# A change to a kernel

A Trainium2 kernel in Tile for eight cores. Each change is traced through the code before it is run; then its result is given, and at the end why.

## The inputs

From the reference program:

~~~python
kernel_name = 'mk_adaln_d1_jaxref_r8_2682d9'
_drawn_inputs = setup_float32
def setup_float32(seed: int=0):
    np.random.seed(seed)
    _w = jnp.asarray
    def _L0_attn_setup():
        import jax, jax.numpy as jnp
        import numpy as np
        DIM_IN, DIM_K, DIM_V, NH = (128, 128, 128, 16)
        DK, DV = (DIM_K // NH, DIM_V // NH)
        key = jax.random.key(0)
        kx, kq, kk, kv = jax.random.split(key, 4)
        x = jax.random.normal(kx, (4, 256, DIM_IN), dtype=jnp.float32)
        Wq = jax.random.normal(kq, (DIM_K, DIM_IN), dtype=jnp.float32) / np.sqrt(DIM_IN)
        Wk = jax.random.normal(kk, (DK, DIM_IN), dtype=jnp.float32) / np.sqrt(DIM_IN)
        Wv = jax.random.normal(kv, (DV, DIM_IN), dtype=jnp.float32) / np.sqrt(DIM_IN)
        return {'x': x, 'Wq': Wq, 'Wk': Wk, 'Wv': Wv}
    _L0_attn_in = _L0_attn_setup()
    def _L0_ffn_setup():
        import jax, jax.numpy as jnp
        import numpy as np
        TOP_K = 2
        key = jax.random.key(0)
        ks = jax.random.split(key, 6)
        B, T, H, E, F = (2, 256, 128, 8, 512)
        s = 0.02
        return {'hidden_states': jax.random.normal(ks[0], (B, T, H), dtype=jnp.float32), 'router_w': jax.random.normal(ks[1], (E, H), dtype=jnp.float32) * s, 'w1': jax.random.normal(ks[2], (E, F, H), dtype=jnp.float32) * s, 'b1': jax.random.normal(ks[3], (E, F), dtype=jnp.float32) * s, 'w2': jax.random.normal(ks[4], (E, H, F), dtype=jnp.float32) * s, 'b2': jax.random.normal(ks[5], (E, H), dtype=jnp.float32) * s}
    _L0_ffn_in = _L0_ffn_setup()
    _L0_c = _w((lambda *s: np.random.randn(*s).astype(np.float32) * 0.05)(8, 128))
    _L0_wmod = _w((lambda *s: np.random.randn(*s).astype(np.float32) * 0.05)(128, 6 * 128) * 128 ** (-0.5))
    _d = {'L0_attn_x': _L0_attn_in['x'], 'L0_attn_Wq': _L0_attn_in['Wq'], 'L0_attn_Wk': _L0_attn_in['Wk'], 'L0_attn_Wv': _L0_attn_in['Wv'], 'L0_ffn_router_w': _L0_ffn_in['router_w'], 'L0_ffn_w1': _L0_ffn_in['w1'], 'L0_ffn_b1': _L0_ffn_in['b1'], 'L0_ffn_w2': _L0_ffn_in['w2'], 'L0_ffn_b2': _L0_ffn_in['b2'], 'L0_c': _L0_c, 'L0_wmod': _L0_wmod}
    _x0 = _d['L0_attn_x']
    _d['L0_attn_x'] = jax.random.normal(jax.random.fold_in(jax.random.key(0), 1), (8, 512, 128), dtype=_x0.dtype)
    del _x0
    return _d
def setup_float32(seed=0):
    import zlib
    import numpy as np
    out = dict(_drawn_inputs(seed))
    spreads = {}
    factors = {'L0_ffn_router_w': 6.366,
     'L0_ffn_w1': 6.052,
     'L0_ffn_b1': 8.0,
     'L0_ffn_w2': 5.951,
     'L0_ffn_b2': 8.0}
    for name, (base, spread) in spreads.items():
        noise = np.random.default_rng([zlib.crc32(name.encode()), seed]).standard_normal(out[name].shape)
        drawn = base * np.exp(spread * noise) if base else spread * noise
        out[name] = jnp.asarray(drawn.astype(out[name].dtype))
    for name, factor in factors.items():
        out[name] = (out[name] * factor).astype(out[name].dtype)
    return out
def setup_inputs():
    return {k: jnp.asarray(v).astype(jnp.bfloat16) for k, v in setup_float32(0).items()}
~~~

## The kernel

This version passes the check below.

~~~python
import dataclasses
from concourse import mybir
import concourse.bass as bass
from concourse.masks import make_identity
AF = mybir.ActivationFunctionType
ALU = mybir.AluOpType
BF = mybir.dt.bfloat16
F32 = mybir.dt.float32
I32 = mybir.dt.int32
U32 = mybir.dt.uint32
SCALE = 8.0 ** -0.5
EPS = 1e-5
def input_shard_spec():
    cores = ("core_a", "core_b", "hbm")
    return {"L0_attn_x": (cores, None, None), "L0_c": (cores, None)}
def kernel(tc, ins, outs):
    nc = tc.nc
    out = outs[0]
    with (
        tc.tile_pool(name="const", bufs=1) as cp,
        tc.tile_pool(name="work", bufs=1) as wp,
        tc.tile_pool(name="pp", bufs=6) as pp,
        tc.tile_pool(name="ps_sc", bufs=3, space=bass.MemoryType.PSUM) as ps_sc,
        tc.tile_pool(name="ps_av", bufs=1, space=bass.MemoryType.PSUM) as ps_av,
        tc.tile_pool(name="ps_mm", bufs=1, space=bass.MemoryType.PSUM) as ps_mm,
    ):
        def mm_tile():
            return ps_mm.tile([128, 512], F32, name="mm")
        def av_tile():
            return ps_av.tile([128, 512], F32, name="av")
        def sc_tile():
            return ps_sc.tile([128, 1024], F32, name="sc")
        def body():
            nc.scalar.preload_act_table_set("natural_log_exp_and_others")
            xt = cp.tile([128, 4, 128], BF, name="xt")
            nc.sync.dma_start(out=xt[:], in_=ins["L0_attn_x"][0].rearrange("(p t) d -> p t d", t=4))
            c_col = cp.tile([128, 1], BF, name="c_col")
            nc.sync.dma_start(out=c_col[:], in_=ins["L0_c"][0:1, :].rearrange("o p -> p o"))
            wmod = cp.tile([128, 768], BF, name="wmod")
            nc.sync.dma_start(out=wmod[:], in_=ins["L0_wmod"][:, :])
            wkv = cp.tile([16, 128], BF, name="wkv")
            nc.sync.dma_start(out=wkv[0:8, :], in_=ins["L0_attn_Wk"][:, :])
            wq = cp.tile([128, 128], BF, name="wq")
            nc.sync.dma_start(out=wq[:], in_=ins["L0_attn_Wq"][:, :])
            nc.sync.dma_start(out=wkv[8:16, :], in_=ins["L0_attn_Wv"][:, :])
            rw = cp.tile([8, 128], BF, name="rw")
            nc.sync.dma_start(out=rw[:], in_=ins["L0_ffn_router_w"][:, :])
            b2n = cp.tile([8, 128], BF, name="b2n")
            nc.sync.dma_start(out=b2n[:], in_=ins["L0_ffn_b2"][:, :])
            w1t0 = cp.tile([128, 8, 512], BF, name="w1t0")
            w2t0 = cp.tile([128, 4, 8, 128], BF, name="w2t0")
            b1z = cp.tile([128, 8, 512], BF, name="b1z")
            ident = cp.tile([128, 128], BF, name="ident")
            make_identity(nc, ident[:])
            wqT = cp.tile([128, 152], BF, name="wqT")
            nc.gpsimd.memset(wqT[:, 128:152], 0.0)
            wkT = cp.tile([128, 128], BF, name="wkT")
            nc.gpsimd.memset(wkT[:], 0.0)
            vz = cp.tile([128, 4, 48], BF, name="vz")
            nc.gpsimd.memset(vz[:], 0.0)
            nc.gpsimd.memset(vz[:, :, 24:25], 1.0)
            epsc = cp.tile([128, 1], F32, name="epsc")
            nc.gpsimd.memset(epsc[:], EPS)
            identf = cp.tile([128, 128], F32, name="identf")
            nc.gpsimd.tensor_copy(identf[:], ident[:])
            mhalf = cp.tile([128, 2], F32, name="mhalf")
            nc.gpsimd.memset(mhalf[:], -0.5)
            iot = cp.tile([128, 8], F32, name="iot")
            nc.gpsimd.iota(iot[:], pattern=[[1, 8]], base=0, channel_multiplier=0, allow_small_or_imprecise_dtypes=True)
            pidx = cp.tile([128, 1], I32, name="pidx")
            nc.gpsimd.iota(pidx[:], pattern=[[1, 1]], base=0, channel_multiplier=1)
            econ = cp.tile([128, 128], F32, name="econ")
            nc.gpsimd.affine_select(econ[:], identf[:], pattern=[[0, 128]], compare_op=ALU.not_equal, fill=-1.0, base=-127, channel_multiplier=1)
            nc.gpsimd.memset(econ[:, 127:128], 0.0)
            onesf = cp.tile([128, 128], F32, name="onesf")
            nc.gpsimd.memset(onesf[:], 1.0)
            xn2f = [wp.tile([128, 2, 128], F32, name=f"xn2f{h}") for h in range(2)]
            wb = [wp.tile([128, 2, 128], BF, name=f"wb{h}") for h in range(2)]
            for h in range(2):
                nc.gpsimd.memset(xn2f[h][:, :, 127:128], 1.0)
                nc.gpsimd.memset(wb[h][:], 0.0)
            b2r = cp.tile([128, 128], BF, name="b2r")
            nc.gpsimd.memset(b2r[:], 0.0)
            nc.gpsimd.memset(b1z[:].rearrange("p e f -> p (e f)").bitcast(F32), 0.0)
            wg16 = cp.tile([128, 2, 128], BF, name="wg16")
            for a in range(2):
                base = wmod[:, 256 + 16 * a:256 + 16 * a + 128]
                nc.gpsimd.tensor_copy(
                    wg16[:, a, :].rearrange("p (g h d) -> p g h d", g=4, h=2),
                    dataclasses.replace(base, ap=[base.ap[0], [32, 4], [8, 2], [1, 16]]))
            w1r = ins["L0_ffn_w1"].rearrange("e f z -> (e f) z")
            w1o = w1t0[:].rearrange("p e f -> p (e f)").unsqueeze(1)
            for i in range(2):
                nc.sync.dma_start_transpose(out=w1o[:, :, 2048 * i:2048 * i + 2048], in_=w1r[2048 * i:2048 * i + 2048, :])
            w2r = ins["L0_ffn_w2"].rearrange("e h f -> (e h) f")
            w2o = w2t0[:].rearrange("p t e h -> p t (e h)")
            for i in range(2):
                nc.sync.dma_start_transpose(out=w2o[:, :, 512 * i:512 * i + 512], in_=w2r[512 * i:512 * i + 512, :])
            nc.sync.dma_start(out=b1z[127:128, :, :], in_=ins["L0_ffn_b1"].rearrange("(o e) f -> o e f", o=1))
            mv = wp.tile([128, 4, 2], F32, name="mv1")
            rs1 = wp.tile([128, 4], F32, name="rs1")
            lnv = wp.tile([128, 4], F32, name="lnv")
            def ln1_stats(a):
                for t in (2 * a, 2 * a + 1):
                    st = wp.tile([128, 6], F32, name=f"st1{t}")
                    nc.vector.bn_stats(st[:], xt[:, t, :])
                    nc.vector.bn_aggr(mv[:, t, :], st[:])
                s = slice(2 * a, 2 * a + 2)
                nc.scalar.activation(lnv[:, s], mv[:, s, 1], AF.Ln, bias=epsc[:])
                nc.scalar.activation(rs1[:, s], lnv[:, s], AF.Exp, scale=-0.5)
            ln1_stats(0)
            nc_ = wp.tile([128, 1], F32, name="nc_")
            nc.vector.tensor_scalar(nc_[:], c_col[:], -1.0, 80.0, op0=ALU.mult, op1=ALU.min)
            ec = wp.tile([128, 1], F32, name="ec")
            nc.scalar.activation(ec[:], nc_[:], AF.Exp)
            ec1 = wp.tile([128, 1], F32, name="ec1")
            nc.vector.tensor_scalar(ec1[:], ec[:], 1.0, None, op0=ALU.add)
            rc = wp.tile([128, 1], F32, name="rc")
            nc.vector.reciprocal(rc[:], ec1[:])
            sc = wp.tile([128, 1], BF, name="sc")
            nc.vector.tensor_tensor(sc[:], rc[:], c_col[:], op=ALU.mult)
            pw = av_tile()
            pwb = pw[:].bitcast(BF)
            nc.tensor.transpose(pwb[:, 128:144], wkv[:], ident[0:16, 0:16])
            nc.tensor.transpose(pwb[:, 0:128], wq[:], ident[:])
            wvT = cp.tile([128, 8], BF, name="wvT")
            nc.scalar.copy(
                wkT[:].rearrange("p (g d) -> p g d", g=4)[:, :, 0:8],
                pwb[:, 128:136].unsqueeze(1).to_broadcast([128, 4, 8]),
            )
            nc.scalar.copy(wqT[:, 0:128], pwb[:, 0:128])
            nc.scalar.copy(wvT[:], pwb[:, 136:144])
            pm = mm_tile()
            for i in range(2):
                nc.tensor.matmul(pm[:, i:i + 1], lhsT=wmod[:, 128 * i:128 * i + 128], rhs=sc[:], start=True, stop=True)
            sa = cp.tile([128, 1], F32, name="sa")
            ca1 = cp.tile([128, 1], F32, name="ca1")
            nc.vector.tensor_scalar(ca1[:], pm[:, 1:2], 1.0, None, op0=ALU.add)
            nc.vector.tensor_copy(sa[:], pm[:, 0:1])
            xn = wp.tile([128, 4, 128], BF, name="xn")
            hT = wp.tile([128, 512], BF, name="hT")
            def ln1_apply(a):
                pt = sc_tile()
                ptb = pt[:].bitcast(BF)
                for k in range(2):
                    t = 2 * a + k
                    nc.vector.tensor_scalar(xn[:, t, :], xt[:, t, :], mv[:, t, 0:1], rs1[:, t:t + 1], op0=ALU.subtract, op1=ALU.mult)
                    nc.tensor.transpose(ptb[:, 128 * k:128 * k + 128], xn[:, t, :], ident[:])
                nc.vector.tensor_scalar(hT[:, 256 * a:256 * a + 256], ptb[:, 0:256], ca1[:], sa[:], op0=ALU.mult, op1=ALU.add)
            ln1_apply(0)
            ln1_stats(1)
            kT = wp.tile([128, 512], BF, name="kT")
            qT = [wp.tile([128, 512], BF, name=f"qT{j}") for j in range(4)]
            def proj(o, w, half):
                nc.tensor.matmul(o, lhsT=w, rhs=hT[:, 256 * half:256 * half + 256], start=True, stop=True)
            def wqv(j):
                return wqT[:, 8 * j:8 * j + 128]
            p0 = mm_tile()
            proj(p0[:, 0:256], wkT[:], 0)
            proj(p0[:, 256:512], wqv(0), 0)
            nc.vector.tensor_copy(kT[:, 0:256], p0[:, 0:256])
            nc.scalar.copy(qT[0][:, 0:256], p0[:, 256:512])
            ln1_apply(1)
            pexp = {}
            def scores(u):
                half, j, ktp = u // 8, (u % 8) // 2, u % 2
                tl = [sc_tile(), sc_tile()]
                for k in range(2):
                    kt = 2 * ktp + k
                    for g in range(4):
                        gp, gi = divmod(g, 2)
                        nc.tensor.matmul(
                            tl[gp][:, 512 * gi + 256 * k:512 * gi + 256 * k + 256],
                            lhsT=kT[32 * g:32 * g + 8, 128 * kt:128 * kt + 128],
                            rhs=qT[j][32 * g:32 * g + 8, 256 * half:256 * half + 256],
                            start=True, stop=True,
                        )
                ps = []
                for gp in range(2):
                    p = pp.tile([128, 1024], BF, name="p")
                    nc.scalar.activation(p[:], tl[gp][:], AF.Exp, scale=SCALE)
                    ps.append(p)
                pexp[u] = ps
            def av(u, pav):
                j, ktp = (u % 8) // 2, u % 2
                a, hh = divmod(j, 2)
                ps = pexp.pop(u)
                for k in range(2):
                    kt = 2 * ktp + k
                    for g in range(4):
                        gp, gi = divmod(g, 2)
                        nc.tensor.matmul(
                            pav[32 * g:32 * g + 32, 256 * a:256 * a + 256],
                            lhsT=vz[:, kt, 16 - 16 * hh:48 - 16 * hh],
                            rhs=ps[gp][:, 512 * gi + 256 * k:512 * gi + 256 * k + 256],
                            start=(hh == 0 and kt == 0), stop=(hh == 1 and kt == 3),
                            skip_group_check=True,
                            tile_position=(0, 32 * g),
                        )
            gate16 = cp.tile([128, 2], F32, name="gate16")
            gbc = cp.tile([128, 1], F32, name="gbc")
            cb1 = cp.tile([128, 1], F32, name="cb1")
            sb_ = cp.tile([128, 1], F32, name="sb_")
            qb = cp.tile([128, 128], BF, name="qb")
            qf = cp.tile([128, 128], F32, name="qf")
            dgb = cp.tile([128, 128], F32, name="dgb")
            gbB = cp.tile([128, 128], F32, name="gbB")
            rwT = cp.tile([128, 8], F32, name="rwT")
            rwQ = cp.tile([128, 8], F32, name="rwQ")
            w1T = cp.tile([128, 8, 512], BF, name="w1T")
            w2T = cp.tile([128, 8, 4, 128], BF, name="w2T")
            def t_k1q1():
                p = av_tile()
                proj(p[:, 0:256], wkT[:], 1)
                proj(p[:, 256:512], wqv(1), 0)
                nc.vector.tensor_copy(kT[:, 256:512], p[:, 0:256])
                nc.vector.tensor_copy(qT[1][:, 0:256], p[:, 256:512])
            def t_vq2():
                p = mm_tile()
                for kt in range(4):
                    nc.tensor.matmul(p[:, 8 * kt:8 * kt + 8], lhsT=hT[:, 128 * kt:128 * kt + 128], rhs=wvT[:], start=True, stop=True)
                proj(p[:, 256:512], wqv(2), 0)
                nc.vector.tensor_copy(vz[:, :, 16:24], p[:, 0:32].rearrange("p (k d) -> p k d", k=4))
                nc.vector.tensor_copy(qT[2][:, 0:256], p[:, 256:512])
            def t_q3():
                p = mm_tile()
                proj(p[:, 0:256], wqv(3), 0)
                pb = p[:].bitcast(BF)
                nc.tensor.transpose(pb[:, 512:520], rw[:], ident[0:8, 0:8])
                nc.vector.tensor_copy(qT[3][:, 0:256], p[:, 0:256])
                nc.vector.tensor_copy(rwT[:], pb[:, 512:520])
            def t_mod():
                p = mm_tile()
                for a in range(2):
                    nc.tensor.matmul(p[:, a:a + 1], lhsT=wg16[:, a, :], rhs=sc[:], start=True, stop=True)
                for o, i in ((2, 5), (3, 3), (4, 4)):
                    nc.tensor.matmul(p[:, o:o + 1], lhsT=wmod[:, 128 * i:128 * i + 128], rhs=sc[:], start=True, stop=True)
                md = wp.tile([128, 5], F32, name="md")
                nc.vector.tensor_copy(md[:], p[:, 0:5])
                nc.vector.tensor_scalar(cb1[:], md[:, 4:5], 1.0, None, op0=ALU.add)
                g3 = md[:, 0:3]
                sgn = wp.tile([128, 3], F32, name="sgn")
                nc.vector.tensor_scalar(sgn[:], g3, 0.0, 2.0, op0=ALU.is_ge, op1=ALU.mult)
                ngm = wp.tile([128, 3], F32, name="ngm")
                nc.vector.tensor_scalar(ngm[:], g3, -1.0, 0.25, op0=ALU.mult, op1=ALU.max)
                mag = wp.tile([128, 3], F32, name="mag")
                nc.vector.tensor_tensor(mag[:], g3, ngm[:], op=ALU.max)
                gt = wp.tile([128, 3], F32, name="gt")
                nc.vector.scalar_tensor_tensor(gt[:], sgn[:], -1.0, mag[:], op0=ALU.add, op1=ALU.mult)
                pm8 = wp.tile([128, 1], I32, name="pm8")
                nc.vector.tensor_scalar(pm8[:], pidx[:], 8, None, op0=ALU.bitwise_and)
                msk = wp.tile([128, 1], F32, name="msk")
                nc.vector.tensor_scalar(msk[:], pm8[:], 0, None, op0=ALU.is_equal)
                gm = wp.tile([128, 2], F32, name="gm")
                nc.vector.tensor_scalar(gm[:], gt[:, 0:2], 1.0, msk[:], op0=ALU.subtract, op1=ALU.mult)
                nc.vector.tensor_scalar(gate16[:], gm[:], 1.0, None, op0=ALU.add)
                nc.vector.tensor_copy(gbc[:], gt[:, 2:3])
                nc.vector.tensor_copy(sb_[:], md[:, 3:4])
                nc.vector.tensor_scalar(qf[:], econ[:], cb1[:], None, op0=ALU.mult)
                nc.vector.tensor_copy(qf[:, 127:128], sb_[:])
                nc.vector.tensor_copy(qb[:], qf[:])
                nc.vector.tensor_scalar(dgb[:], identf[:], gbc[:], None, op0=ALU.mult)
            def t_q4(j):
                p = mm_tile()
                proj(p[:, 0:256], wqv(j), 1)
                proj(p[:, 256:512], wqv(j + 1), 1)
                nc.vector.tensor_copy(qT[j][:, 256:512], p[:, 0:256])
                nc.vector.tensor_copy(qT[j + 1][:, 256:512], p[:, 256:512])
            def t_gbrw():
                p = mm_tile()
                nc.tensor.matmul(p[:, 0:128], lhsT=onesf[:], rhs=dgb[:], start=True, stop=True)
                nc.tensor.matmul(p[:, 128:136], lhsT=qf[:], rhs=rwT[:], start=True, stop=True)
                nc.vector.tensor_copy(gbB[:], p[:, 0:128])
                nc.vector.tensor_copy(rwQ[:], p[:, 128:136])
                nc.vector.tensor_tensor(b2r[0:8, :], b2n[:], gbB[0:8, :], op=ALU.mult)
                for e in range(8):
                    nc.gpsimd.tensor_tensor(
                        w2T[:, e, :, :], w2t0[:, :, e, :],
                        gbB[:].unsqueeze(1).to_broadcast([128, 4, 128]), op=ALU.mult)
            def t_w1(e):
                p = mm_tile()
                nc.tensor.matmul(p[:], lhsT=qb[:], rhs=w1t0[:, e, :], start=True, stop=True)
                nc.vector.tensor_tensor(w1T[:, e, :], p[:], b1z[:, e, :], op=ALU.add)
            accS = [wp.tile([128, 2, 256], F32, name=f"accS{h}") for h in range(2)]
            x1 = [wp.tile([128, 2, 128], F32, name=f"x1{h}") for h in range(2)]
            xTb = [wp.tile([128, 256], BF, name=f"xTb{h}") for h in range(2)]
            xTf = [wp.tile([128, 256], F32, name=f"xTf{h}") for h in range(2)]
            acc = [wp.tile([128, 2, 128], F32, name=f"acc{h}") for h in range(2)]
            wts = [wp.tile([128, 2, 8], F32, name=f"wts{h}") for h in range(2)]
            def post_evac(h, pav, a):
                nc.vector.tensor_scalar(accS[h][:, a, :], pav[:, 256 * a:256 * a + 256], gate16[:, a:a + 1], None, op0=ALU.mult)
            def post1(h, pt):
                pv = pt.rearrange("p (t g a q) -> p t g a q", t=2, g=4, a=2)
                for t in range(2):
                    for a in range(2):
                        nc.tensor.transpose(pv[:, t, :, a, :], accS[h][:, a, 128 * t:128 * t + 128], identf[:])
                ph = pt.rearrange("p (s q) -> p s q", q=16)
                rec = wp.tile([128, 32], F32, name=f"rec{h}")
                nc.vector.reciprocal(rec[:].unsqueeze(2), ph[:, :, 8:9])
                at = wp.tile([128, 32, 8], F32, name=f"at{h}")
                nc.vector.tensor_tensor(at[:], ph[:, :, 0:8], rec[:].unsqueeze(2).to_broadcast([128, 32, 8]), op=ALU.mult)
                nc.vector.tensor_tensor(
                    x1[h][:].rearrange("p a b -> p (a b)"), at[:].rearrange("p a b -> p (a b)"),
                    xt[:, 2 * h:2 * h + 2, :].rearrange("p a b -> p (a b)"), op=ALU.add)
                mv2 = wp.tile([128, 2, 2], F32, name=f"mv2{h}")
                for t in range(2):
                    st = wp.tile([128, 6], F32, name=f"st2{h}{t}")
                    nc.vector.bn_stats(st[:], x1[h][:, t, :])
                    nc.vector.bn_aggr(mv2[:, t, :], st[:])
                ve = wp.tile([128, 2], F32, name=f"ve{h}")
                nc.vector.tensor_scalar(ve[:], mv2[:, :, 1], EPS, None, op0=ALU.add)
                rs = wp.tile([128, 2], F32, name=f"rs2{h}")
                nc.gpsimd.tensor_tensor(rs[:], ve[:], mhalf[:], op=ALU.pow)
                for t in range(2):
                    nc.vector.tensor_scalar(xn2f[h][:, t, 0:127], x1[h][:, t, 0:127], mv2[:, t, 0:1], rs[:, t:t + 1], op0=ALU.subtract, op1=ALU.mult)
            def post2(h, pt):
                for t in range(2):
                    nc.tensor.transpose(pt[:, 128 * t:128 * t + 128], xn2f[h][:, t, :], identf[:])
                nc.vector.tensor_copy(xTb[h][:], pt[:, 0:256])
                nc.vector.tensor_copy(xTf[h][:], pt[:, 0:256])
            def post3(h, pt, use_exp):
                for t in range(2):
                    nc.tensor.matmul(pt[:, 8 * t:8 * t + 8], lhsT=xTf[h][:, 128 * t:128 * t + 128], rhs=rwQ[:], start=True, stop=True)
                lg = wp.tile([128, 2, 8], F32, name=f"lg{h}")
                nc.vector.tensor_copy(lg[:].rearrange("p a b -> p (a b)"), pt[:, 0:16])
                mx = wp.tile([128, 2, 8], F32, name=f"mx{h}")
                ix = wp.tile([128, 2, 8], U32, name=f"ix{h}")
                for t in range(2):
                    nc.vector.max_with_indices(mx[:, t, :], ix[:, t, :], lg[:, t, :])
                df = wp.tile([128, 2], F32, name=f"df{h}")
                nc.vector.tensor_tensor(df[:].unsqueeze(2), mx[:, :, 1:2], mx[:, :, 0:1], op=ALU.subtract)
                ixf = wp.tile([128, 2, 8], F32, name=f"ixf{h}")
                nc.vector.tensor_copy(ixf[:].rearrange("p a b -> p (a b)"), ix[:].rearrange("p a b -> p (a b)"))
                w01 = wp.tile([128, 2, 2], F32, name=f"w01{h}")
                tw = wp.tile([128, 2], F32, name=f"tw{h}")
                if use_exp:
                    nc.scalar.activation(tw[:], df[:], AF.Exp)
                    e1 = wp.tile([128, 2], F32, name=f"e1{h}")
                    nc.vector.tensor_scalar(e1[:], tw[:], 1.0, None, op0=ALU.add)
                    nc.vector.reciprocal(w01[:, :, 0], e1[:])
                    nc.vector.tensor_tensor(w01[:, :, 1], w01[:, :, 0], tw[:], op=ALU.mult)
                else:
                    nc.scalar.activation(tw[:], df[:], AF.Tanh, scale=0.5)
                    nc.vector.tensor_scalar(w01[:, :, 0], tw[:], -0.5, 0.5, op0=ALU.mult, op1=ALU.add)
                    nc.vector.tensor_scalar(w01[:, :, 1], tw[:], 0.5, 0.5, op0=ALU.mult, op1=ALU.add)
                for t in range(2):
                    w0 = wp.tile([128, 8], F32, name=f"wa_{h}_{t}")
                    nc.vector.tensor_scalar(w0[:], iot[:], ixf[:, t, 0:1], w01[:, t, 0:1], op0=ALU.is_equal, op1=ALU.mult)
                    w1_ = wp.tile([128, 8], F32, name=f"wc_{h}_{t}")
                    nc.vector.tensor_scalar(w1_[:], iot[:], ixf[:, t, 1:2], w01[:, t, 1:2], op0=ALU.is_equal, op1=ALU.mult)
                    nc.vector.tensor_tensor(wts[h][:, t, :], w0[:], w1_[:], op=ALU.add)
                nc.vector.tensor_copy(wb[h][:, :, 0:8], wts[h][:])
            wbT = [wp.tile([128, 256], BF, name=f"wbT{h}") for h in range(2)]
            def post4(h, pt):
                ptb = pt.bitcast(BF)
                for t in range(2):
                    nc.tensor.transpose(ptb[:, 128 * t:128 * t + 128], wb[h][:, t, :], ident[:])
                nc.vector.tensor_copy(wbT[h][:], ptb[:, 0:256])
            def post5(h, pt):
                for t in range(2):
                    nc.tensor.matmul(pt[:, 128 * t:128 * t + 128], lhsT=wbT[h][:, 128 * t:128 * t + 128], rhs=b2r[:], start=True, stop=True)
                nc.vector.tensor_tensor(acc[h][:].rearrange("p a b -> p (a b)"), pt[:, 0:256], x1[h][:].rearrange("p a b -> p (a b)"), op=ALU.add)
            pavs = {}
            misc = {
                1: [t_q3],
                2: [t_mod],
                3: [lambda: t_q4(0)],
                4: [lambda: t_q4(2), lambda: post_evac(0, pavs[0], 0)],
                5: [t_gbrw, lambda: t_w1(0)],
                6: [lambda: t_w1(1)],
                7: [lambda: t_w1(2)],
                8: [lambda: post_evac(0, pavs[0], 1), lambda: t_w1(3)],
                9: [lambda: post1(0, mm_tile()[:])],
                10: [lambda: t_w1(4)],
                11: [lambda: post2(0, mm_tile()[:])],
                12: [lambda: post3(0, mm_tile()[:], True), lambda: post_evac(1, pavs[1], 0)],
                13: [lambda: t_w1(5)],
                14: [lambda: post4(0, mm_tile()[:])],
                15: [lambda: post5(0, mm_tile()[:]), lambda: t_w1(6)],
            }
            scores(0)
            t_k1q1()
            t_vq2()
            for u in range(16):
                if u + 1 < 16:
                    scores(u + 1)
                if u >= 1:
                    h = (u - 1) // 8
                    if h not in pavs:
                        pavs[h] = av_tile()[:]
                    av(u - 1, pavs[h])
                for f in misc.get(u, []):
                    f()
            nc.scalar.preload_act_table_set("gelu_and_others")
            av(15, pavs[1])
            post_evac(1, pavs[1], 1)
            outb = cp.tile([128, 4, 128], BF, name="outb")
            ges = {}
            def moe_a(h, e):
                ph = sc_tile()
                for ft in range(4):
                    nc.tensor.matmul(ph[:, 256 * ft:256 * ft + 256], lhsT=w1T[:, e, 128 * ft:128 * ft + 128], rhs=xTb[h][:], start=True, stop=True)
                g_ = pp.tile([128, 1024], BF, name="p")
                nc.scalar.activation(g_[:], ph[:], AF.Gelu)
                ges[(h, e)] = g_
            def moe_b(h, e):
                g_ = ges.pop((h, e))
                po = (mm_tile() if e % 2 == 0 else av_tile())[:]
                for t in range(2):
                    for ft in range(4):
                        nc.tensor.matmul(po[:, 128 * t:128 * t + 128], lhsT=g_[:, 256 * ft + 128 * t:256 * ft + 128 * t + 128], rhs=w2T[:, e, ft, :], start=(ft == 0), stop=(ft == 3))
                for t in range(2):
                    dst = outb[:, 2 * h + t, :] if e == 7 else acc[h][:, t, :]
                    nc.vector.scalar_tensor_tensor(dst, po[:, 128 * t:128 * t + 128], wts[h][:, t, e:e + 1], acc[h][:, t, :], op0=ALU.mult, op1=ALU.add)
            seq = [(h, e) for h in range(2) for e in range(8)]
            post_tasks = {
                0: [lambda: post1(1, sc_tile()[:, 0:512])],
                1: [lambda: t_w1(7)],
                3: [lambda: post2(1, sc_tile()[:, 0:512])],
                4: [lambda: post3(1, sc_tile()[:, 0:512], False)],
                6: [lambda: post4(1, sc_tile()[:, 0:512])],
                7: [lambda: post5(1, sc_tile()[:, 0:512])],
            }
            moe_a(*seq[0])
            for i, s in enumerate(seq):
                if i + 1 < len(seq):
                    moe_a(*seq[i + 1])
                for f in post_tasks.get(i, []):
                    f()
                moe_b(*s)
            return outb
        with tc.manual_schedule():
            outb = body()
        every = wp.tile([128, 8, 512], BF, name="every")
        with tc.collective(replica_groups=[list(range(8))], shared_outs=[every[:]], sems=1) as cc:
            (recv,) = cc.sems
            cc.remote_dma_broadcast_einops(every[:], outb[:].rearrange("p a b -> p (a b)"), remote_sem=recv, repeat="R p f -> S p R f")
            cc.wait_inc(recv, 16, acquire=[every[:]])
        nc.sync.dma_start(out=out.rearrange("r (p t) d -> p r (t d)", t=4), in_=every[:])
~~~

## The check

Each version is built for the chip and then run in the instruction-level simulator with its race detector on. The run must end, and the outputs must be finite and agree with the reference within bounds. A version can fail by a data race, a semaphore race, a deadlock, NaN or inf, wrong values, a read of memory that it has not written, or a refusal by the build. The simulator fills memory that was never written with NaN and refuses most reads of bytes that still belong to an earlier tile. Tile gives a tile its slot at its first write; tiles of one tag take their slots in the order in which the code first writes them, while other ready work may be reordered; a deadlock over slots is found when the kernel is built.

## Change 1, to the kernel above

~~~diff
--- before.py
+++ after.py
@@ -209,6 +209,7 @@
             rwQ = cp.tile([128, 8], F32, name="rwQ")
             w1T = cp.tile([128, 8, 512], BF, name="w1T")
             w2T = cp.tile([128, 8, 4, 128], BF, name="w2T")
+            hold = []
             def t_k1q1():
                 p = av_tile()
                 proj(p[:, 0:256], wkT[:], 1)
@@ -224,13 +225,14 @@
                 nc.vector.tensor_copy(qT[2][:, 0:256], p[:, 256:512])
             def t_q3():
                 p = mm_tile()
+                hold.append(p)
                 proj(p[:, 0:256], wqv(3), 0)
                 pb = p[:].bitcast(BF)
                 nc.tensor.transpose(pb[:, 512:520], rw[:], ident[0:8, 0:8])
                 nc.vector.tensor_copy(qT[3][:, 0:256], p[:, 0:256])
                 nc.vector.tensor_copy(rwT[:], pb[:, 512:520])
             def t_mod():
-                p = mm_tile()
+                p = hold.pop()[:, 384:512]
                 for a in range(2):
                     nc.tensor.matmul(p[:, a:a + 1], lhsT=wg16[:, a, :], rhs=sc[:], start=True, stop=True)
                 for o, i in ((2, 5), (3, 3), (4, 4)):
@@ -362,21 +364,21 @@
                 nc.vector.tensor_tensor(acc[h][:].rearrange("p a b -> p (a b)"), pt[:, 0:256], x1[h][:].rearrange("p a b -> p (a b)"), op=ALU.add)
             pavs = {}
             misc = {
-                1: [t_q3],
-                2: [t_mod],
-                3: [lambda: t_q4(0)],
-                4: [lambda: t_q4(2), lambda: post_evac(0, pavs[0], 0)],
-                5: [t_gbrw, lambda: t_w1(0)],
+                1: [t_q3, t_mod],
+                2: [lambda: t_q4(0)],
+                3: [lambda: t_q4(2)],
+                4: [t_gbrw],
+                5: [lambda: t_w1(0)],
                 6: [lambda: t_w1(1)],
                 7: [lambda: t_w1(2)],
-                8: [lambda: post_evac(0, pavs[0], 1), lambda: t_w1(3)],
+                8: [lambda: post_evac(0, pavs[0], 0), lambda: post_evac(0, pavs[0], 1), lambda: t_w1(3)],
                 9: [lambda: post1(0, mm_tile()[:])],
                 10: [lambda: t_w1(4)],
-                11: [lambda: post2(0, mm_tile()[:])],
-                12: [lambda: post3(0, mm_tile()[:], True), lambda: post_evac(1, pavs[1], 0)],
-                13: [lambda: t_w1(5)],
-                14: [lambda: post4(0, mm_tile()[:])],
-                15: [lambda: post5(0, mm_tile()[:]), lambda: t_w1(6)],
+                11: [lambda: t_w1(5)],
+                12: [lambda: post2(0, mm_tile()[:])],
+                13: [lambda: post3(0, mm_tile()[:], True)],
+                14: [lambda: t_w1(6)],
+                15: [lambda: post4(0, mm_tile()[:])],
             }
             scores(0)
             t_k1q1()
@@ -393,6 +395,7 @@
                     f()
             nc.scalar.preload_act_table_set("gelu_and_others")
             av(15, pavs[1])
+            post_evac(1, pavs[1], 0)
             post_evac(1, pavs[1], 1)
             outb = cp.tile([128, 4, 128], BF, name="outb")
             ges = {}
@@ -415,21 +418,23 @@
             seq = [(h, e) for h in range(2) for e in range(8)]
             post_tasks = {
                 0: [lambda: post1(1, sc_tile()[:, 0:512])],
-                1: [lambda: t_w1(7)],
                 3: [lambda: post2(1, sc_tile()[:, 0:512])],
-                4: [lambda: post3(1, sc_tile()[:, 0:512], False)],
-                6: [lambda: post4(1, sc_tile()[:, 0:512])],
-                7: [lambda: post5(1, sc_tile()[:, 0:512])],
+                5: [lambda: post3(1, sc_tile()[:, 0:512], False)],
+                7: [lambda: post4(1, sc_tile()[:, 0:512])],
+                8: [lambda: post5(1, sc_tile()[:, 0:512])],
             }
             moe_a(*seq[0])
+            t_w1(7)
+            moe_a(*seq[1])
+            post5(0, av_tile()[:])
             for i, s in enumerate(seq):
-                if i + 1 < len(seq):
+                if 2 <= i + 1 < len(seq):
                     moe_a(*seq[i + 1])
+                moe_b(*s)
                 for f in post_tasks.get(i, []):
                     f()
-                moe_b(*s)
             return outb
-        with tc.manual_schedule():
+        with tc.manual_schedule(engines={mybir.EngineType.PE, mybir.EngineType.Activation}):
             outb = body()
         every = wp.tile([128, 8, 512], BF, name="every")
         with tc.collective(replica_groups=[list(range(8))], shared_outs=[every[:]], sems=1) as cc:
~~~

### Trace

1. The diff, in order.
 - `hold = []`: a Python list, no memory.
 - `t_q3` appends its `mm` tile. `t_mod` pops it and works in columns 384:512 instead of taking a new `mm` tile.
 - `misc`: `t_mod` joins `t_q3` at u=1. `t_q4`, `t_gbrw` and `t_w1` shift, both `post_evac(0, ...)` sit at u=8, `post2(0)`/`post3(0)`/`post4(0)` move to 12/13/15, and `post5(0)` leaves the table, as does `post_evac(1, pavs[1], 0)`.
 - After `av(15)`: `post_evac(1, pavs[1], 0)` is added. It touches `accS[1]`.
 - `post_tasks`: `t_w1(7)` leaves. `post3(1)`, `post4(1)`, `post5(1)` move from 4, 6, 7 to 5, 7, 8.
 - Prologue: `moe_a(0,0)`, `t_w1(7)`, `moe_a(0,1)`, `post5(0, av_tile()[:])`.
 - Loop: `moe_a` is guarded by `2 <= i + 1`, and `moe_b(*s)` now precedes the post tasks.
 - `manual_schedule` names only PE and Activation.

2. PSUM total. `sc` is 1024 fp32 = 4096 bytes = 2 banks, times 3 slots = 6. `av` is 1 bank and `mm` is 1. The sum stays 8 of 8, as no pool changed.

3. Do the shared columns in the `t_q3` tile overlap? `proj(p[:, 0:256], ...)` takes fp32 columns 0 to 255. `pb[:, 512:520]` is bf16, which is fp32 columns 256 to 259. `t_mod` takes 384 to 388. These are disjoint. Each `t_mod` matmul has `start=True, stop=True`. The Trainium skill's page on PSUM says that such a start clears bits over the whole bank and quadrants but leaves data, so Q3 and the router transpose remain readable. No later matmul adds onto them. The DVE reads in `t_q3` and PE writes in `t_mod` share a bank of one tile, and the dependency tracking serializes same-bank pairs of two engines within a tensor. The next `mm` tile is `t_q4(0)` at u=2, whose first write follows the `md` copy. `hold` has exactly one entry when popped, because `[t_q3, t_mod]` runs left to right.

4. Are the moved setup products written before use? `t_mod` (u=1) writes `qf`, `qb`, `dgb`, `gate16`, `cb1`. `t_gbrw` (u=4) reads `dgb`, `qf` and the `rwT` of u=1. `t_w1(0)` (u=5) reads `qb`. `post_evac(0, ...)` (u=8) reads `gate16`. For Q halves, u=7 calls `scores(8)`, half 1, j=0, needing `qT[0][:, 256:512]` from `t_q4(0)` at u=2; j=2 needs u=3. All come earlier.

5. Does delaying `post_evac(0, pavs[0], 0)` to u=8 lose the a=0 half? `av(0)` to `av(3)` build columns 0:256 and `av(4)` starts columns 256:512, clearing bits of the quadrant. By the PSUM page only bits clear, and no a=0 matmul follows `av(3)`. `av(7)` runs at u=8 before the evacuations, since `av(u - 1, ...)` precedes the `misc` loop. `pavs[1]` is first written by `av(8)` at u=9 and waits for both reads on the single `av` slot. For half 1, both evacuations come after `av(15)`, and `post1(1)` at i=0 reads `accS[1]` afterwards.

6. Half-0 post chain: `post1` u=9, `post2` u=12, `post3` u=13, `post4` u=15, then `post5(0)` after the loop on a new `av` tile. PE order there: `av(15)`, `moe_a(0,0)`, `t_w1(7)`, `moe_a(0,1)`, `post5(0)`. The `av` slot needs `post_evac(1, ..., 0)` and `(1, ..., 1)`, DVE instructions that need only `av` results and `gate16`. Nothing in them waits on a later PE instruction, so no cycle forms. `t_w1(7)` on `mm` follows `post4(0)`'s copy. `post5(0)` writes `acc[0]`; `moe_b(0,0)` at i=0 then reads it. That order is right for h=0.

7. Weights for experts: `t_w1` 0 to 3 at u=5 to 8, 4 at u=10, 5 at 11, 6 at 14, 7 in the prologue. `moe_a(0,7)` is issued at i=6. No expert reads unwritten `w1T`. `sc` slots: in trip i=0, `moe_a(*seq[1])` is already out, the guard `2 <= 1` is false, `moe_b(0,0)` runs, then `post1(1)` takes `sc`. Three slots rotate, each freed by a GELU or DVE read that depends on earlier PE work. `p` tiles: at most two GELU results wait, of six slots.

8. Half-1 chain against the loop. `seq[8]` is (1,0).
 - i=0: `post1(1)`. i=3: `post2(1)` writes `xTb[1]`. i=5: `post3(1)` writes `wts[1]`.
 - i=7: `moe_a(*seq[8])` reads `xTb[1]`, written at i=3. Then `moe_b(0,7)`, then `post4(1)` writes `wbT[1]`.
 - i=8: `moe_a(*seq[9])`, then `moe_b(1,0)`, then `post5(1)`.
 Question: who writes `acc[1]` before `moe_b(1,0)`? That call has e=0, so `dst` is `acc[h][:, t, :]`, and it issues `scalar_tensor_tensor(dst, po..., wts[h]..., acc[h][:, t, :], ...)`, reading `acc[1]`.

9. Writers of `acc[1]`: `post5(1)`, whose line is `nc.vector.tensor_tensor(acc[h][:]..., pt[:, 0:256], x1[h]..., op=ALU.add)`, and `moe_b(1, e)` itself. There is no memset of `acc`; its allocation line only calls `wp.tile`. `post5(1)` now stands in `post_tasks[8]`, run after `moe_b(*s)` of the same trip. So `moe_b(1,0)` is the first access to `acc[1]`, reading 128 × 128 fp32 values that nothing has written. Before the change, `post5(1)` ran at i=7, a trip earlier.

10. Could freeing the DVE from manual order put `post5(1)` first? Dependencies are taken in traced order: `post5(1)` writes what `moe_b(1,0)` read and wrote, so it must come after on every schedule. It would also overwrite expert 0's term of half 1, leaving that contribution out of the result. That is a second, later fault.

11. Activation tables: `post3(0)` with Exp runs at u=13 before the GELU preload; `post3(1)` uses Tanh, as in the half-1 form already there. The new operands are DVE reads of PSUM and PE writes to PSUM, both legal. The `manual_schedule(engines=...)` argument is not defined in the printed lines, so no verdict rests on it.

12. Weighing: the shared `mm` tile, the delayed evacuations and the slot rotations close. The read of `acc[1]` at i=8 precedes every write on all schedules. The expected first failure is a read of never-written memory; NaN would be the visible form if that read were let through, and a lost expert term lies behind it.

Verdict before the run: it reads memory that it has not written, or goes out of bounds (chance of passing: 3 in 100).

### Result

The version read memory that it had not written, or went out of bounds.

~~~text
concourse.bass_interp.WorkerFailure: Worker process crashed during simulation: 1 (exit code 1), 2 (exit code 1), 3 (exit code 1), 4 (exit code 1), 5 (exit code 1), 6 (exit code 1), 7 (exit code 1), 8 (exit code 1)
Worker 1 raised RuntimeError: Attempt to read data for sbuf tensor acc1_269 (id: 76) accessed memory that's uninitialized
(The other workers' errors are in this exception's `raised`, and on stderr.)
~~~

## Trying a fix

Step 9 of the trace found this fault. The tensor `acc1_269` is `acc[1]`, which `moe_b(1,0)` reads at i=8 before `post5(1)` writes it. Worker 1 reports it; (id: 76) adds nothing more. The repair has to put `post5(1)` before that call, while `wbT[1]` stays ahead of it.

~~~diff
--- before.py
+++ after.py
@@ -421,6 +421,5 @@
                 3: [lambda: post2(1, sc_tile()[:, 0:512])],
                 5: [lambda: post3(1, sc_tile()[:, 0:512], False)],
-                7: [lambda: post4(1, sc_tile()[:, 0:512])],
-                8: [lambda: post5(1, sc_tile()[:, 0:512])],
+                7: [lambda: post4(1, sc_tile()[:, 0:512]), lambda: post5(1, sc_tile()[:, 0:512])],
             }
             moe_a(*seq[0])
~~~

At i=7 the order becomes `moe_a(1,0)`, `moe_b(0,7)`, `post4(1)`, `post5(1)`; `moe_b(1,0)` follows at i=8, so `acc[1]` is written first and expert 0's term survives. `post5(1)` takes the `sc` slot of `moe_a(0,7)`, whose GELU waits on nothing later; three slots suffice. `acc[0]` already has its writer in the prologue. A small risk remains in trips that the crash kept from running. Chance of passing: 93 in 100.

The patched version passed the check.

The patched version passes, so the build accepts the slot rotation at i=7 and no trip after the crash hides another fault that the check sees; it was not run on a chip. The patch cures the fault: `acc[1]` is written before its first read. It gives up the deferral of `post5(1)` to key 8 and puts it right behind `post4(1)`, with no expert's matmuls between them. `acc[0]` needs no mending.

## Why change 1 failed

The rule that a read of unwritten memory fails comes from the check; the order comes from the code. Before the change, key 7 of `post_tasks` protected these lines: `post5(1)` was traced in trip 7, ahead of `moe_b(1,0)` in trip 8.

A chip would be harmed too (not run): by the code's order, expert 0's term would be added to leftover bytes and then overwritten by `post5(1)`, so half 1 loses that term.

The trace in hindsight. The trace's forecast was right, and steps 8 to 10 decided it. Step 9's count is short: 128 × 128 values is what one `scalar_tensor_tensor` reads, and `moe_b(1,0)` issues it for both values of `t`, so the call reads 128 × 256. The second fault, step 10's lost expert term, goes with the first in the patched version, as the write now precedes the accumulation. That version keeps the shared `t_q3` tile, the delayed evacuations and `manual_schedule(engines=...)`, so its pass settles those doubts for the check, though not for a chip. Step 11 left the scheduling argument open, since its definition is not printed; the patched version builds and passes with it.

To carry over. When a loop body is reordered or its table of deferred tasks is re-keyed, trace the trip where the consumer first touches each accumulator and confirm that its initialising write is traced before that access: ahead of the loop, in an earlier trip or earlier in that trip.
